# Causal attention and gated feed-forward block with two normalisations, eight sequences

A Trainium2 kernel in raw Bass, and a series of changes to it. Each change is traced through the code, then its result is given.

The kernel walks 320 units: eight sequences, four head groups each, ten units per group. The tensor engine forms the scores twice. The first pass fills `mx_ps` 18 units ahead, and the vector engine reduces each row to its maximum in `m_max`; the pool engine splits these into `m_part`, the vector engine transposes them into `m_turn`, and the sync engine copies them into rows of `q_st`, so that the second pass into `ex_ps` already holds the maximum and can be exponentiated. Transposes, projections and feed-forward products share the bank `sh_ps` at the units named in the five schedule tables, ordered by `sh_full` and `sh_read`. All ordering between engines is by explicit semaphore counts, and the last sequence finishes in a tail worked in two halves.

## The inputs

The reference program's inputs, by name, type and shape:

~~~text
L0_attn_x: float32 [8, 512, 128]
L0_attn_w_attn: float32 [128, 384]
L0_attn_b_attn: float32 [384]
L0_attn_w_proj: float32 [128, 128]
L0_attn_b_proj: float32 [128]
L0_ffn_W_r: float32 [128, 128]
L0_ffn_W_k: float32 [128, 128]
L0_ffn_W_v: float32 [128, 128]
L0_ffn_mu_r: float32 [128]
L0_ffn_mu_k: float32 [128]
~~~

## The kernel

This version passes the check below. Parts that the changes do not touch are left out, as marked.

~~~python
from contextlib import ExitStack
import concourse.bass as bass
from concourse import mybir
F32 = mybir.dt.float32
BF16 = mybir.dt.bfloat16
U32 = mybir.dt.uint32
ALU = mybir.AluOpType
ACT = mybir.ActivationFunctionType
P = 128
NB, T, C = 8, 512, 128
NH = 16
HD = C // NH
NT = T // P
HG = 4
SLOTS = NH // HG
SCALE = float(HD) ** -0.5
EPS = 1e-5
LOWEST = -3.4e38
MASKED = -1e30
Q_PARTS = (0, 0, 0, 1, 1, 2)
K_PARTS = (0, 1, 2, 0, 1, 0)
BANDS = 8
MAX_BAND, MAX_STEP = len(Q_PARTS), 32
PAIRS = SLOTS // 2
SIDES = 2
STACKED = NH // SIDES
VW = 32
PCOL = (0, 512, 1024, 896)
PW = 1280
def fills(whole, halves, shared, first):
    sides = (first, 1 - first)
    return [(s, [(2 * s + p, t) for t in tiles]) for tiles in (whole, halves) for p in range(HG // 2) for s in sides] + \
        [(s, [(2 * s + p, shared) for p in range(HG // 2)]) for s in sides]
EX_FILLS = fills((0,), (1, 3), 2, 0)
MX_FILLS = fills((3,), (2, 0), 1, 1)
EX_UNITS, MX_UNITS = len(EX_FILLS), len(MX_FILLS)
ZERO_AFTER = ((0, 4), (1, 8), (3, 8), (2, 10))
PV_ORDER = [t for t, _ in ZERO_AFTER]
STEPS = MX_UNITS
GROUPS = NB * SLOTS
UNITS = GROUPS * STEPS
PER_SEQ = SLOTS * STEPS
LEAD = 18
TURN_AT = 0
PV_AT = {1: 0, 3: 1, 6: 2, 8: 3}
ROW_DMAS = P // 32
PE_AT = {'xT': 2, 'q': 5, 'k': 8, 'v': 13, 'proj': 16, 'x1T': 29, 'kT': 33, 'r': 36, 'kv': 39}
ACT_AT = {'xT': 3, 'q': 5, 'q_full': 5, 'k': 8, 'k_full': 10, 'q_mid': 10, 'v': 13, 'k_mid': 14, 'norm2': 7, 'norm2b': 19, 'norm1': 22, 'norm1b': 23, 'share0': 29, 'share1': 29, 'share2': 30, 'share3': 30, 'kT': 33, 'r': 36}
DVE_AT = {'aggregates2': 2, 'rows1': 7, 'rden1': 8, 'ynT': 13, 'add1': 16, 'stats1': 18, 'stats1b': 17, 'aggregates1': 18, 'rows0': 28, 'rden0': 35, 'gated': 39, 'stats2': 1}
POOL_AT = {'deviations2': 4, 'q_rest': 4, 'k_rest': 11, 'q_low': 11, 'yn1': 9, 'k_low': 15, 'residual': 36, 'deviations1': 17, 'mix1': 27, 'mix0': 31, 'yn0': 39, 'squares': 34, 'add2': 37}
SP_AT = {'q_high': 2, 'k_high': 2, 'q_mid': 2, 'q_low': 7, 'k_mid': 13, 'k_low': 13, 'store': 18, 'x_res': 25, 'x_in': 33}
MX_BANKS, EX_BANKS = 3, 3
def head_of(g, h):
    return h * SLOTS + g
def side_of(g, h):
    s, p = divmod(h, HG // 2)
    return slice(s * P // SIDES, (s + 1) * P // SIDES), g * (HG // 2) + p
def maxima_group(unit):
    group, u = divmod(unit + LEAD, STEPS)
    return group if u == STEPS - 1 and group < GROUPS else None
def turned_group(unit):
    group, u = divmod(unit + LEAD, STEPS)
    return group - 1 if u == TURN_AT and 0 < group <= GROUPS else None
def place(unit):
    return unit // PER_SEQ, unit // STEPS, unit % STEPS
SHARED_ORDER = sorted(PE_AT, key=PE_AT.get)
HEAD_ORDER = "xT q k v wT bp".split()
def shared_uses():
    n, at = 0, {}
# ... lines 70 to 80 left out
SHARED_USES = shared_uses()
def wait(eng, sem, value):
    if value > 0:
        eng.wait_ge(sem, value)
def block_kernel(nc, x, w_attn, b_attn, w_proj, b_proj, W_r, W_k, W_v, mu_r, mu_k, out):
    with ExitStack() as ctx:
        def sb(name, shape, dt=F32):
            return ctx.enter_context(nc.sbuf_tensor(name, shape, dt))
        def sem(name):
            return ctx.enter_context(nc.semaphore(name))
        ident = sb("ident", [P, P])
        mask_wide = sb("mask_wide", [P, T])
        neg_one = sb("neg_one", [2 * NH, T], BF16)
        zero_b = sb("zero_b", [2 * NH, T], BF16)
        w_in = sb("w_in", [P, 3 * C])
        w_q = sb("w_q", [P, C])
        w_k = sb("w_k", [P, C])
        w_o = sb("w_o", [P, C])
# ... lines 99 to 147 left out
        def bank_of(name):
            return ctx.enter_context(nc.psum_tensor(name, [P, T], F32))
        mx_ps = [bank_of(f"mx_ps{i}") for i in range(MX_BANKS)]
        ex_ps = [bank_of(f"ex_ps{i}") for i in range(EX_BANKS)]
        pv_ps = bank_of("pv_ps")
        sh_ps = bank_of("sh_ps")
        w_in_loaded, w_loaded = sem("w_in_loaded"), sem("w_loaded")
        b_q_loaded, b_k_loaded, vecs_loaded = sem("b_q_loaded"), sem("b_k_loaded"), sem("vecs_loaded")
        xin_loaded = [sem(f"xin_loaded{i}") for i in range(2)]
        xres_loaded = [sem(f"xres_loaded{i}") for i in range(2)]
        ident_ready, row_consts = sem("ident_ready"), sem("row_consts")
        q_zeroed, k_zeroed = sem("q_zeroed"), sem("k_zeroed")
        vals_ready, small_consts = sem("vals_ready"), sem("small_consts")
        mask_ready = sem("mask_ready")
        w_qk_ready, b_v_ready, mu_ready = sem("w_qk_ready"), sem("b_v_ready"), sem("mu_ready")
        ones_stacked = [sem(f"ones_stacked{i}") for i in range(2)]
        q_stacked, k_stacked = sem("q_stacked"), sem("k_stacked")
        rows_stacked = sem("rows_stacked")
        mx_full, mx_read = sem("mx_full"), sem("mx_read")
        ex_full, exp_done = sem("ex_full"), sem("exp_done")
        m_hi, m_parts, m_turned = sem("m_hi"), sem("m_parts"), sem("m_turned")
        causal = sem("causal")
        pv_done, rows_done, rden_done = sem("pv_done"), sem("rows_done"), sem("rden_done")
        yn_done, ynT_done = sem("yn_done"), sem("ynT_done")
        sh_full, sh_read = sem("sh_full"), sem("sh_read")
        high = [sem("q_high"), sem("k_high")]
        rest_done = [sem("q_rest_done"), sem("k_rest_done")]
        mid = [sem("q_mid"), sem("k_mid")]
        low = [sem("q_low"), sem("k_low")]
        xres_ready = sem("xres_ready")
# ... lines 178 to 196 left out
        Q_DMAS = 16 * (len(Q_PARTS) + 1)
        K_DMAS = 16 * len(K_PARTS)
        ROWS_STACKED = 16 * ROW_DMAS
        def has_prev(b):
            return b >= 1
        def has_next(b):
            return b <= NB - 2
        def wait_full(eng, name, b):
            wait(eng, sh_full, SHARED_USES[b, name])
        def wait_read(eng, name, b):
            wait(eng, sh_read, SHARED_USES[b, name])
        def load_bias(eng, bias, i, loaded):
            for side in range(SIDES):
                for p in range(HG // 2):
                    first = side * P // SIDES
                    heads = b_attn[i * C + first + p * SLOTS * HD:i * C + first + (p + 1) * SLOTS * HD]
                    eng.dma_start(bias[first + p:first + P // SIDES:HG // 2, :], heads.rearrange("(g d a) -> d g a", d=HD, a=1),
                                  allow_slow_non_contiguous=True).then_inc(loaded, 16)
        def stack_part(eng, which, part, b):
            st, part_of, stacked = ((q_st[b % 2], q_part, q_stacked), (k_st[b % 2], k_part, k_stacked))[which]
            wait(eng, (high, mid, low)[part][which], b + 1)
            for band, band_part in enumerate((Q_PARTS, K_PARTS)[which]):
                if band_part == part:
                    eng.dma_start(st[band::BANDS, :, :], part_of[:, part, :]).then_inc(stacked, 16)
# ... lines 221 to 223 left out
        HALF = T // 2
# ... lines 225 to 230 left out
        def _(sp):
            def clear_rows(b):
                wait(sp, exp_done, (b - 1) * PER_SEQ)
                sp.dma_start(q_st[b % 2][MAX_BAND::MAX_STEP, :, :], zero_b[:, :]).then_inc(q_stacked, 16)
            def stack_maxima(group):
                b, g = divmod(group, SLOTS)
                wait(sp, m_turned, group + 1)
                rows = q_st[b % 2][MAX_BAND::MAX_STEP, 2 * g:2 * g + 2, :].rearrange("j p (t a r) -> j (p t) a r", t=NT, r=32)
                for a in range(ROW_DMAS):
                    sp.dma_start(rows[:, :, a, :], m_turn[group % 2][a * 32:(a + 1) * 32, :]).then_inc(rows_stacked, 16)
            def store(b):
                wait(sp, o_done, b * NT + NT)
                sp.dma_start(out_d[b], o_sb[:, :, :]).then_inc(stored, 16)
            sp.dma_start(x_in[0][:, :, :], x_d[0]).then_inc(xin_loaded[0], 16)
            load_bias(sp, b_q, 0, b_q_loaded)
            sp.wait_ge(row_consts, 2)
# ... lines 247 to 257 left out
            sp.dma_start(b_o[:, :], b_proj.partition_broadcast(P)).then_inc(vecs_loaded, 16)
            for i, m in enumerate((mu_r, mu_k)):
                sp.dma_start(mu[i][:, :], m.rearrange("(p a) -> p a", a=1)).then_inc(vecs_loaded, 16)
            sp.dma_start(x_in[1][:, :, :], x_d[1]).then_inc(xin_loaded[1], 16)
            sp.wait_ge(k_zeroed, 2)
            sp.dma_start(k_st[1][MAX_BAND::MAX_STEP, :, :], neg_one[:, :]).then_inc(ones_stacked[1], 16)
            sp.wait_ge(q_zeroed, 3)
            for unit in range(-LEAD, 0):
                if turned_group(unit) is not None:
                    stack_maxima(turned_group(unit))
            for unit in range(UNITS):
                b, at = divmod(unit, PER_SEQ)
                if turned_group(unit) is not None:
                    stack_maxima(turned_group(unit))
                if has_next(b):
                    if at == SP_AT["q_high"]:
                        clear_rows(b + 1)
                        stack_part(sp, 0, 0, b + 1)
                    if at == SP_AT["k_high"]:
                        stack_part(sp, 1, 0, b + 1)
                    if at == SP_AT["q_mid"]:
                        stack_part(sp, 0, 1, b + 1)
                    if at == SP_AT["q_low"]:
# ... lines 281 to 287 left out
                if at == SP_AT["x_res"]:
                    if b >= 2:
                        wait_read(sp, "proj", b - 1)
                    sp.dma_start(x_res[b % 2][:, :, :], x_d[b]).then_inc(xres_loaded[b % 2], 16)
                if at == SP_AT["x_in"] and b + 2 < NB:
                    wait_read(sp, "xT", b - 1)
                    sp.dma_start(x_in[b % 2][:, :, :], x_d[b + 2]).then_inc(xin_loaded[b % 2], 16)
            store(NB - 2)
            for half in range(2):
# ... lines 297 to 302 left out
        def _(pe):
            mm = pe.matmul
            def free_bank(name, b):
                wait(pe, sh_read, SHARED_USES[b, name] - 1)
            def transpose4(name, b, src):
                free_bank(name, b)
                for t in range(NT):
                    last = pe.transpose(sh_ps[:, t * P:(t + 1) * P], src(t), ident[:, :])
                last.then_inc(sh_full, 1)
            def product4(name, b, lhs, rhs):
                free_bank(name, b)
                for t in range(NT):
                    last = mm(sh_ps[:, t * P:(t + 1) * P], lhs[:, t * P:(t + 1) * P], rhs, start=True, stop=True)
                last.then_inc(sh_full, 1)
            def product(name, b, lhs, rhs):
                free_bank(name, b)
                mm(sh_ps[:, :], lhs, rhs, start=True, stop=True).then_inc(sh_full, 1)
            def x_transposed(step_b, b):
                wait(pe, xin_loaded[b % 2], (b // 2 + 1) * 16)
                transpose4("xT", step_b, lambda t: x_in[b % 2][:, t, :])
            def queries(step_b):
                wait_read(pe, "xT", step_b)
                product("q", step_b, w_q[:, :], xT[:, :])
            def keys(step_b):
                product("k", step_b, w_k[:, :], xT[:, :])
            def values(step_b):
                product4("v", step_b, xT, w_in[:, 2 * C:3 * C])
            def maxima(unit):
                b, group, u = place(unit)
                if unit % PER_SEQ == 0:
                    wait(pe, q_stacked, b * Q_DMAS + Q_DMAS)
                    wait(pe, k_stacked, b * K_DMAS + K_DMAS)
                wait(pe, mx_read, unit - MX_BANKS + 1)
                ps, at = mx_ps[unit % MX_BANKS], 0
                for h, t in MX_FILLS[u][1]:
# ... lines 338 to 342 left out
            def logits(unit):
                b, group, u = place(unit)
                if u == 0:
                    wait(pe, rows_stacked, (group + 1) * ROWS_STACKED)
                wait(pe, exp_done, unit - EX_BANKS + 1)
                ps, at = ex_ps[unit % EX_BANKS], 0
                for h, t in EX_FILLS[u][1]:
                    n, (side, slot) = T - t * P, side_of(group % SLOTS, h)
                    last = mm(ps[:, at:at + n], k_st[b % 2][side, slot, t * P:(t + 1) * P], q_st[b % 2][side, slot, t * P:T],
                              start=True, stop=True)
                    at += n
                last.then_inc(ex_full, 1)
            def weighted_values(group, t):
                b, g = divmod(group, SLOTS)
                wait(pe, causal, group * NT + PV_ORDER.index(t) + 1)
                if t == 0 and g % 2 == 0:
                    wait(pe, rows_done, group // 2)
                if t == 0 and g == 0:
                    wait_read(pe, "v", b - 1)
                for h in range(HG):
                    last = mm(pv_ps[h * VW:(h + 1) * VW, t * P:T], vals[b % 2][:, t, head_of(g, h), :],
                              probs[group % 2][:, h, PCOL[t]:PCOL[t] + T - t * P],
                              start=(t == 0 and g % 2 == 0), stop=(t == PV_ORDER[-1] and g % 2 == 1),
                              skip_group_check=True)
                if t == PV_ORDER[-1]:
                    last.then_inc(pv_done, 1)
            def project(step_b, b):
                wait(pe, ynT_done, b + 1)
                product4("proj", step_b, ynT, w_o[:, :])
            def x1_transposed(step_b, b):
                wait(pe, x1_done, b * NT + NT)
                transpose4("x1T", step_b, lambda t: x1[:, t, :])
            def ffn_in(step_b, b):
                wait(pe, mixed, b * 2 + 1)
                product("kT", step_b, w_ffnT[:, 1, :], mixT[1][:, :])
            def ffn_gate(step_b, b):
                wait(pe, mixed, b * 2 + 2)
                product4("r", step_b, mixT[0], w_ffnT[:, 0, :])
            def ffn_out(step_b, b):
                wait(pe, kact_done, b + 1)
                product4("kv", step_b, kact, w_ffnT[:, 2, :])
            pe.wait_ge(ident_ready, 2)
            x_transposed(-1, 0)
            pe.wait_ge(w_qk_ready, 4)
            queries(-1)
            keys(-1)
            values(-1)
            pe.wait_ge(ones_stacked[0], 16)
            for unit in range(LEAD):
# ... lines 392 to 398 left out
                if unit == LEAD - 5:
                    pe.wait_ge(b_v_ready, 1)
                    free_bank("bp", -1)
                    mm(sh_ps[:, 0:C], b_v_wide[:, :], w_o[:, :], start=True, stop=True).then_inc(sh_full, 1)
            pe.wait_ge(ones_stacked[1], 16)
            for unit in range(UNITS):
# ... lines 405 to 419 left out
                if has_prev(b):
# ... lines 421 to 426 left out
                    if at == PE_AT["r"]:
                        ffn_gate(b, b - 1)
                    if at == PE_AT["kv"]:
                        ffn_out(b, b - 1)
            last_b = NB - 1
            for t in PV_ORDER:
                weighted_values(GROUPS - 1, t)
            for half in range(2):
                pe.wait_ge(ynT_half, half + 1)
                for t in half_tiles(half):
                    last = mm(proj_ps[half][:, in_bank(t)], ynT[:, t * P:(t + 1) * P], w_o[:, :], start=True, stop=True)
                last.then_inc(proj_half, 1)
            for half in range(2):
                pe.wait_ge(x1_done, last_b * NT + half_tiles(half).stop)
                for t in half_tiles(half):
                    last = pe.transpose(x1T_ps[half][:, in_bank(t)], x1[:, t, :], ident[:, :])
                last.then_inc(x1T_half, 1)
            for half in range(2):
                cols = half_cols(half)
                pe.wait_ge(mixed_half, 2 * half + 1)
                mm(kT_ps[half][:, 0:HALF], w_ffnT[:, 1, :], mixT[1][:, cols], start=True, stop=True
                   ).then_inc(kT_half, 1)
                pe.wait_ge(mixed_half, 2 * half + 2)
                for t in half_tiles(half):
                    last = mm(r_ps[half][:, in_bank(t)], mixT[0][:, t * P:(t + 1) * P], w_ffnT[:, 0, :],
                              start=True, stop=True)
                last.then_inc(r_half, 1)
            for half in range(2):
                pe.wait_ge(kact_half, half + 1)
                for t in half_tiles(half):
                    last = mm(kv_ps[half][:, in_bank(t)], kact[:, t * P:(t + 1) * P], w_ffnT[:, 2, :],
                              start=True, stop=True)
                last.then_inc(kv_half, 1)
        @block.scalar
        def _(act):
            def copy(name, b, dst, cols=T):
                wait_full(act, name, b)
                act.activation(dst, sh_ps[0:dst.shape[0], 0:cols], ACT.Copy).then_inc(sh_read, 1)
            def exps(unit):
                b, group, u = place(unit)
# ... lines 467 to 478 left out
            def highs(i, step_b, b):
                name, part, _, _, bias = q_and_k[i]
                wait(act, (q_stacked, k_stacked)[i], b * (Q_DMAS, K_DMAS)[i])
                wait_full(act, name, step_b)
                act.activation(part[:, 0, :], sh_ps[:, :], ACT.Identity, bias=bias[:, 0:1]).then_inc(high[i], 1)
            def fulls(i, step_b, b):
                name, _, full, _, bias = q_and_k[i]
                wait(act, rest_done[i], b - 1)
                act.activation(full[:, :], sh_ps[:, :], ACT.Identity, bias=bias[:, 0:1]).then_inc(sh_read, 1)
            def mids(i, step_b, b):
                name, part, _, rest, _ = q_and_k[i]
                if b == 0:
                    wait_read(act, name, step_b)
                else:
                    wait(act, rest_done[i], b)
                act.activation(part[:, 1, :], rest[:, :], ACT.Copy).then_inc(mid[i], 1)
            def values(step_b, b):
                wait(act, pv_done, b * SLOTS - SLOTS)
                wait_full(act, "v", step_b)
                dst = vals[b % 2][:, :, :, :].rearrange("p t (i s) w -> p (t i) s w", s=2)
                src = sh_ps[:, :].rearrange("p (i s d) -> p i s d", s=2, d=HD)
                for s in range(2):
                    last = act.activation(dst[:, :, s, s * HD:(s + 1) * HD], src[:, :, s, :], ACT.Copy)
                last.then_inc(sh_read, 1)
            def attention_normed(b, tiles):
                wait(act, h2_done, b)
                wait(act, shift_ready[0], b + 1)
                for t in tiles:
                    act.activation(x1[:, t, :], h1[:, t, :], ACT.Identity, scale=rstd[0][:, t:t + 1],
                                   bias=shift[0][:, t:t + 1]).then_inc(x1_done, 1)
            def share(i, step_b, b):
                wait(act, mixed, b * 2)
                wait_full(act, "x1T", step_b)
                m = 1 - i // 2
                if i % 2 == 0:
                    act.activation(mix_cur[m][:, :], sh_ps[:, :], ACT.Copy, scale=mu[m][:, 0:1])
                else:
                    act.activation(mix_prev[m][:, 1:T], sh_ps[:, 0:T - 1], ACT.Copy, scale=mu_rest[m][:, 0:1]
                                   ).then_inc(key_shares if i == 1 else sh_read, 1)
            def ffn_normed(b, tiles):
                wait(act, stored, b * 16)
                wait(act, shift_ready[1], b + 1)
                for t in tiles:
                    act.activation(o_sb[:, t, :], h2[:, t, :], ACT.Identity, scale=rstd[1][:, t:t + 1],
                                   bias=shift[1][:, t:t + 1]).then_inc(o_done, 1)
            def rectify(step_b):
                wait_full(act, "kT", step_b)
                act.activation(relu[:, :], sh_ps[:, :], ACT.Relu).then_inc(sh_read, 1)
            def gates(step_b):
                wait_full(act, "r", step_b)
                act.activation(gate[:, :, :], sh_ps[:, :].rearrange("p (t c) -> p t c", t=NT), ACT.Tanh, scale=0.5
                               ).then_inc(sh_read, 1)
# ... lines 531 to 546 left out
            act.activation(w_ffnT[:, 0:2, :].rearrange("p w c -> p (w c)"), sh_ps[:, 0:2 * C], ACT.Copy)
            act.activation(w_ffnT[:, 2, :], sh_ps[:, 2 * C:3 * C], ACT.Copy, scale=0.5).then_inc(sh_read, 1)
            act.wait_ge(vals_ready, 6)
            act.wait_ge(mu_ready, 2)
# ... lines 551 to 584 left out
            for half in range(2):
                first, n = (1, HALF) if half == 0 else (HALF + 1, HALF - 1)
                act.wait_ge(x1T_half, half + 1)
                for i in (1, 0):
                    act.activation(mix_prev[i][:, first:first + n], x1T_ps[half][:, 0:n], ACT.Copy,
                                   scale=mu_rest[i][:, 0:1]).then_inc(prev_half, 1)
            for half in range(2):
                tiles, cols = half_tiles(half), half_cols(half)
                act.wait_ge(kT_half, half + 1)
                act.activation(relu[:, cols], kT_ps[half][:, 0:HALF], ACT.Relu).then_inc(relu_half, 1)
                act.wait_ge(r_half, half + 1)
                act.activation(gate[:, tiles.start:tiles.stop, :],
                               r_ps[half][:, 0:HALF].rearrange("p (t c) -> p t c", c=C), ACT.Tanh, scale=0.5
                               ).then_inc(gate_half, 1)
        @block.vector
        def _(dve):
            def reduce_maxima(unit):
                _, group, u = place(unit)
                if u == 0:
                    wait(dve, m_parts, group - 1)
                wait(dve, mx_full, unit + 1)
                at = 0
                for h, t in MX_FILLS[u][1]:
                    n = (t + 1) * P
                    last = dve.tensor_tensor_reduce(
                        out=masked[unit % len(masked)][:, at:at + n], in0=mx_ps[unit % MX_BANKS][:, at:at + n],
                        in1=mask_wide[:, T - n:T], op0=ALU.add, op1=ALU.max, scale=1.0, scalar=LOWEST,
                        accum_out=m_max[group % 2][:, h, t:t + 1])
                    at += n
                last.then_inc(mx_read, 1)
            def turn_maxima(group):
                wait(dve, m_parts, group + 1)
                wait(dve, rows_stacked, (group - 1) * ROWS_STACKED)
                dve.transpose(m_turn[group % 2][:, :], m_part[:, :, :, :].rearrange("p s a i -> p (s a i)")
                              ).then_inc(m_turned, 1)
            def rows_back(b, j):
                wait(dve, pv_done, b * SLOTS + 2 * j + 2)
                wait(dve, yn_done, 2 * b + j)
                dve.transpose(y_rows[:, :, :].rearrange("p a w -> p (a w)"), pv_ps[:, :]).then_inc(rows_done, 1)
            def denominators(b, j):
                wait(dve, rows_done, 2 * b + j + 1)
                dve.reciprocal(rden[:, :, :], y_rows[:, :, 2 * HD:2 * HD + 2]).then_inc(rden_done, 1)
            def channels_back(step_b, b):
                wait(dve, yn_done, 2 * b + 2)
                if b:
                    wait_full(dve, "proj", step_b - 1)
                dve.transpose(ynT[:, :], yn[:, :, :, :, :].rearrange("p a j s d -> p (a j s d)")).then_inc(ynT_done, 1)
            def statistics(i, b, src, tiles):
                for t in tiles:
                    dve.bn_stats(stats[i][:, t, :], src[:, t, :]).then_inc(bn[i], 1)
            def aggregates(i, b):
                wait(dve, rstd_ready[i], b)
                wait(dve, bn[i], b * NT + NT)
                for t in range(NT):
                    dve.bn_aggr(mv[i][:, t, :], stats[i][:, t, :]).then_inc(mean_var[i], 1)
            def attention_added(step_b, b):
                wait(dve, xres_ready, b + 1)
                wait(dve, x1_done, b * NT)
                wait_full(dve, "proj", step_b)
                dve.tensor_tensor(h1[:, :, :], sh_ps[:, :].rearrange("p (t c) -> p t c", t=NT), x_res[b % 2][:, :, :],
                                  ALU.add).then_inc(sh_read, 1)
            def attention_statistics(step_b, b, tiles=range(NT)):
                wait_read(dve, "proj", step_b)
                statistics(0, b, h1, tiles)
            def ffn_gated(step_b, b):
                wait(dve, h2_done, b)
                wait_full(dve, "kv", step_b)
                wait_read(dve, "r", step_b)
                dve.scalar_tensor_tensor(out=gated[:, :, :], in0=gate[:, :, :], scalar=1.0,
                                         in1=sh_ps[:, :].rearrange("p (t c) -> p t c", t=NT),
                                         op0=ALU.add, op1=ALU.mult).then_inc(sh_read, 1)
            def ffn_statistics(b):
                wait(dve, h2_done, b + 1)
                statistics(1, b, h2, range(NT))
            q_and_k = (("q", q_part, q_rest, b_q), ("k", k_part, k_rest, b_k))
            def first_rests(i):
                name, part, rest, bias = q_and_k[i]
                dve.wait_ge(high[i], 1)
                wait_full(dve, name, -1)
                dve.scalar_tensor_tensor(out=rest[:, :], in0=sh_ps[:, :], scalar=bias[:, 0:1], in1=part[:, 0, :],
                                         op0=ALU.add, op1=ALU.subtract).then_inc(sh_read, 1)
            def first_lows(i):
                _, part, rest, _ = q_and_k[i]
                dve.wait_ge(mid[i], 1)
                dve.tensor_tensor(part[:, 2, :], rest[:, :], part[:, 1, :], ALU.subtract).then_inc(low[i], 1)
            dve.memset(q_st[0][:, 0:STACKED // 2, :].bitcast(U32), 0).then_inc(q_zeroed, 1)
            dve.wait_ge(w_in_loaded, 16)
            for i, w in enumerate((w_q, w_k)):
                for side in range(SIDES):
                    half = slice(side * C // SIDES, (side + 1) * C // SIDES)
                    dve.tensor_copy(w[:, half].rearrange("p (d g i) -> p d g i", d=HD, g=SLOTS),
                                    w_in[:, i * C:(i + 1) * C][:, half].rearrange("p (i g d) -> p d g i", d=HD, g=SLOTS)
                                    ).then_inc(w_qk_ready, 1)
            dve.memset(q_st[0][:, STACKED // 2:STACKED, :].bitcast(U32), 0).then_inc(q_zeroed, 1)
            dve.wait_ge(b_q_loaded, 64)
            first_rests(0)
            first_lows(0)
            dve.wait_ge(b_k_loaded, 64)
            first_rests(1)
            first_lows(1)
            dve.memset(q_st[1][:, :, :].bitcast(U32), 0).then_inc(q_zeroed, 1)
            dve.wait_ge(mask_ready, 2)
            for unit in range(LEAD):
                reduce_maxima(unit)
                if turned_group(unit - LEAD) is not None:
                    turn_maxima(turned_group(unit - LEAD))
                if unit == LEAD - 9:
                    dve.wait_ge(vecs_loaded, 64)
                    dve.tensor_copy(b_v_wide[:, :], b_v[:, 0:1].to_broadcast([P, P])).then_inc(b_v_ready, 1)
                    for i in range(2):
                        dve.tensor_scalar(mu_rest[i][:, :], mu[i][:, :], -1.0, 1.0, ALU.mult, ALU.add).then_inc(mu_ready, 1)
                if unit == LEAD - 3:
                    wait_full(dve, "bp", -1)
                    dve.tensor_tensor(b_out[:, :], sh_ps[:, 0:C], b_o[:, :], ALU.add).then_inc(sh_read, 1)
            for unit in range(UNITS):
                if unit + LEAD < UNITS:
                    reduce_maxima(unit + LEAD)
                if turned_group(unit) is not None:
                    turn_maxima(turned_group(unit))
                b, at = divmod(unit, PER_SEQ)
                if at == DVE_AT["rows0"]:
                    rows_back(b, 0)
                if at == DVE_AT["rden0"]:
                    denominators(b, 0)
                if b >= 2 and at == DVE_AT["stats2"]:
                    ffn_statistics(b - 2)
                if b >= 2 and at == DVE_AT["aggregates2"]:
# ... lines 712 to 731 left out
            aggregates(1, last_b - 1)
            dve.wait_ge(pv_done, GROUPS)
            dve.wait_ge(yn_done, 2 * NB - 1)
            for half in range(2):
# ... lines 736 to 741 left out
            for half in range(2):
                here = half_blocks(half)
                dve.wait_ge(rden_half, half + 1)
                dve.tensor_tensor(yn[:, here, 1, :, :], y_rows[:, here, 0:2 * HD].rearrange("p a (s d) -> p a s d", s=2),
                                  rden[:, here, :].unsqueeze(3).to_broadcast([P, T // 64, 2, HD]), ALU.mult
                                  ).then_inc(yn_half, 1)
            wait_full(dve, "proj", last_b)
            for half in range(2):
                dve.wait_ge(yn_half, half + 1)
                dve.transpose(ynT[:, half_cols(half)], yn[:, half_blocks(half), :, :, :].rearrange("p a j s d -> p (a j s d)")
                              ).then_inc(ynT_half, 1)
            def sum_statistics(i, half, total, total_done):
                tiles = half_tiles(half)
                dve.wait_ge(total_done, half + 1)
                for t in tiles:
                    dve.bn_stats(stats[i][:, t, :], total[:, t, :]).then_inc(bn[i], 1)
                dve.wait_ge(bn[i], last_b * NT + tiles.stop)
                for t in tiles:
                    dve.bn_aggr(mv[i][:, t, :], stats[i][:, t, :]).then_inc(mean_var[i], 1)
            def half_normed(i, half, total, dst, done):
                dve.wait_ge(rstd_ready[i], last_b + half + 1)
                for t in half_tiles(half):
                    dve.tensor_scalar(dst[:, t, :], total[:, t, :], mv[i][:, t, 0:1], rstd[i][:, t:t + 1],
                                      ALU.subtract, ALU.mult).then_inc(done, 1)
            dve.wait_ge(xres_ready, NB)
            dve.wait_ge(x1_done, last_b * NT)
            dve.wait_ge(rstd_ready[0], last_b)
            for half in range(2):
                tiles = half_tiles(half)
                dve.wait_ge(proj_half, half + 1)
                dve.tensor_tensor(h1[:, tiles.start:tiles.stop, :],
                                  proj_ps[half][:, 0:HALF].rearrange("p (t c) -> p t c", c=C),
                                  x_res[last_b % 2][:, tiles.start:tiles.stop, :], ALU.add).then_inc(h1_half, 1)
                sum_statistics(0, half, h1, h1_half)
            dve.wait_ge(h2_done, last_b)
            for half in range(2):
                half_normed(0, half, h1, x1, x1_done)
            dve.wait_ge(rstd_ready[1], last_b)
            for half in range(2):
                dve.wait_ge(prev_half, 2 * half + 2)
                cols = half_cols(half)
                for i in (1, 0):
                    dve.scalar_tensor_tensor(out=mixT[i][:, cols], in0=x1T_ps[half][:, 0:HALF], scalar=mu[i][:, 0:1],
                                             in1=mix_prev[i][:, cols], op0=ALU.mult, op1=ALU.add
                                             ).then_inc(mixed_half, 1)
            for half in range(2):
                cols = half_cols(half)
                dve.wait_ge(relu_half, half + 1)
                dve.tensor_tensor(kact[:, cols], relu[:, cols], relu[:, cols], ALU.mult).then_inc(kact_half, 1)
            dve.wait_ge(o_done, last_b * NT)
            for half in range(2):
# ... lines 793 to 799 left out
                dve.wait_ge(gated_half, half + 1)
                dve.tensor_tensor(h2[:, here, :], gated[:, here, :], x1[:, here, :], ALU.add).then_inc(h2_half, 1)
                sum_statistics(1, half, h2, h2_half)
            dve.wait_ge(stored, 16 * last_b)
# ... lines 804 to 806 left out
        def _(pool):
            def zero_behind(group, t):
                after = dict(ZERO_AFTER)[t]
                wait(pool, exp_done, group * EX_UNITS + after)
                blocks = probs[group % 2][:, :, PCOL[t]:PCOL[t] + P]
                pool.affine_select(out=blocks, in_=blocks, compare_op=ALU.is_ge, fill=0.0, base=0,
                                   pattern=[[0, HG], [1, P]], channel_multiplier=-1).then_inc(causal, 1)
            def split_maxima(group):
                sides = m_max[group % 2][:, :, :].rearrange("p (s i) t -> p s (i t)", s=SIDES)
                wait(pool, mx_read, (group + 1) * MX_UNITS)
                wait(pool, m_turned, group)
                pool.tensor_copy(m_part[:, :, 0, :], sides).then_inc(m_hi, 1)
                wait(pool, m_hi, group + 1)
                pool.tensor_tensor(m_part[:, :, 1, :], sides, m_part[:, :, 0, :], ALU.subtract).then_inc(m_parts, 1)
            q_and_k = (("q", q_part, q_full, q_rest), ("k", k_part, k_full, k_rest))
            def rests(i, step_b, b):
                name, part, full, rest = q_and_k[i]
                wait(pool, high[i], b + 1)
                wait(pool, mid[i], b)
                wait(pool, low[i], b)
                wait_read(pool, name, step_b)
                pool.tensor_tensor(rest[:, :], full[:, :], part[:, 0, :], ALU.subtract).then_inc(rest_done[i], 1)
            def lows(i, b):
                _, part, _, rest = q_and_k[i]
                wait(pool, mid[i], b + 1)
                pool.tensor_tensor(part[:, 2, :], rest[:, :], part[:, 1, :], ALU.subtract).then_inc(low[i], 1)
            def normalise(b, j):
                wait(pool, rden_done, 2 * b + j + 1)
                if j == 0:
                    wait(pool, ynT_done, b)
                pool.tensor_tensor(yn[:, :, j, :, :], y_rows[:, :, 0:2 * HD].rearrange("p a (s d) -> p a s d", s=2),
                                   rden[:, :, :].unsqueeze(3).to_broadcast([P, T // 32, 2, HD]), ALU.mult
                                   ).then_inc(yn_done, 1)
            def residual_biased(b):
                wait(pool, xres_loaded[b % 2], (b // 2 + 1) * 16)
                pool.tensor_tensor(x_res[b % 2][:, :, :], x_res[b % 2][:, :, :],
                                   b_out[:, :].unsqueeze(1).to_broadcast([P, NT, C]), ALU.add).then_inc(xres_ready, 1)
            def deviations(i, b):
                wait(pool, mean_var[i], b * NT + NT)
                wait(pool, (x1_done, o_done)[i], b * NT)
                pool.tensor_scalar(var_eps[i][:, :], mv[i][:, :, 1], EPS, None, ALU.add).then_inc(var_ready[i], 1)
                pool.tensor_scalar(neg_mean[i][:, :], mv[i][:, :, 0], -1.0, None, ALU.mult).then_inc(neg_mean_ready[i], 1)
                wait(pool, var_ready[i], b + 1)
                pool.tensor_tensor(rstd[i][:, :], var_eps[i][:, :], exponent[:, :], ALU.pow).then_inc(rstd_ready[i], 1)
                wait(pool, neg_mean_ready[i], b + 1)
                wait(pool, rstd_ready[i], b + 1)
                pool.tensor_tensor(shift[i][:, :], neg_mean[i][:, :], rstd[i][:, :], ALU.mult).then_inc(shift_ready[i], 1)
            def mix(i, step_b, b):
                if i == 1:
                    wait(pool, key_shares, b + 1)
                else:
                    wait_read(pool, "x1T", step_b)
                if has_prev(b):
                    wait_full(pool, ("r", "kT")[i], step_b - 1)
                pool.tensor_tensor(mixT[i][:, :], mix_cur[i][:, :], mix_prev[i][:, :], ALU.add).then_inc(mixed, 1)
            def squares(step_b):
                wait_read(pool, "kT", step_b)
                pool.tensor_tensor(kact[:, :], relu[:, :], relu[:, :], ALU.mult).then_inc(kact_done, 1)
            def ffn_added(step_b, b):
                wait_read(pool, "kv", step_b)
                wait(pool, x1_done, b * NT + NT)
                wait(pool, o_done, b * NT)
                wait(pool, bn[1], b * NT)
                pool.tensor_tensor(h2[:, :, :], gated[:, :, :], x1[:, :, :], ALU.add).then_inc(h2_done, 1)
            def values_prepared(i):
                pool.memset(vals[i][:, :, :, :], 0.0).then_inc(vals_ready, 1)
                pool.wait_ge(vals_ready, 3 * i + 1)
                dst = vals[i][:, :, :, :].rearrange("p t (i s) w -> p (t i) s w", s=2)
                for s in range(2):
                    pool.memset(dst[:, :, s, 2 * HD + s:2 * HD + s + 1], 1.0).then_inc(vals_ready, 1)
# ... lines 877 to 881 left out
            pool.memset(zero_b[:, :], 0.0).then_inc(row_consts, 1)
            pool.memset(k_st[0][:, :, :].bitcast(U32), 0).then_inc(k_zeroed, 1)
            pool.memset(mask_wide[:, :], 0.0).then_inc(mask_ready, 1)
            pool.wait_ge(mask_ready, 1)
            pool.affine_select(out=mask_wide[:, T - P:T], in_=mask_wide[:, T - P:T], compare_op=ALU.is_ge,
                               fill=MASKED, base=0, pattern=[[-1, P]], channel_multiplier=1).then_inc(mask_ready, 1)
            values_prepared(0)
            pool.memset(k_st[1][:, :, :].bitcast(U32), 0).then_inc(k_zeroed, 1)
            values_prepared(1)
            pool.memset(exponent[:, :], -0.5).then_inc(small_consts, 1)
            for i in range(2):
                pool.memset(mix_prev[i][:, 0:1], 0.0).then_inc(small_consts, 1)
            pool.wait_ge(small_consts, 3)
            for unit in range(-LEAD, 0):
                if maxima_group(unit) is not None:
                    split_maxima(maxima_group(unit))
            wait_read(pool, "bp", -1)
            for unit in range(UNITS):
                b, at = divmod(unit, PER_SEQ)
                group, u = divmod(unit, STEPS)
                if maxima_group(unit) is not None:
                    split_maxima(maxima_group(unit))
                for t, after in ZERO_AFTER:
                    if u == after - 1:
                        zero_behind(group, t)
                if at == POOL_AT["residual"]:
                    residual_biased(b)
                if at == POOL_AT["yn0"]:
                    normalise(b, 0)
                if at == POOL_AT["deviations2"] and b >= 2:
# ... lines 912 to 943 left out
_INS = ["L0_attn_x", "L0_attn_w_attn", "L0_attn_b_attn", "L0_attn_w_proj", "L0_attn_b_proj",
        "L0_ffn_W_r", "L0_ffn_W_k", "L0_ffn_W_v", "L0_ffn_mu_r", "L0_ffn_mu_k"]
def kernel(**inputs):
# ... lines 947 to 952 left out
    for name in _INS:
        a = _np.ascontiguousarray(inputs[name])
        arrays[f"in_{name}_dram"] = a
        args.append(nc.dram_tensor(f"in_{name}_dram", a.shape, _mybir.dt.from_np(a.dtype), kind="ExternalInput").ap())
    shape = inputs["L0_attn_x"].shape
    args.append(nc.dram_tensor("out_0_dram", shape, _mybir.dt.float32, kind="ExternalOutput").ap())
# ... lines 959 to 962 left out
~~~

## The check

Each version is built for the chip and then run in the instruction-level simulator with its race detector on. The run must end, and the outputs must be finite and agree with the reference within bounds. A version can fail by a data race (a PSUM bank conflict among them), a semaphore race, a deadlock, NaN or inf, wrong values, a read of memory that it has not written, or a refusal by the build. The simulator fills memory that was never written with NaN and refuses most reads of bytes that still belong to an earlier tile.

## Change 1, to the kernel above

~~~diff
--- before.py
+++ after.py
@@ -686,8 +686,6 @@
             dve.wait_ge(mask_ready, 2)
             for unit in range(LEAD):
                 reduce_maxima(unit)
-                if turned_group(unit - LEAD) is not None:
-                    turn_maxima(turned_group(unit - LEAD))
                 if unit == LEAD - 9:
                     dve.wait_ge(vecs_loaded, 64)
                     dve.tensor_copy(b_v_wide[:, :], b_v[:, 0:1].to_broadcast([P, P])).then_inc(b_v_ready, 1)
~~~

The change removes the call to `turn_maxima` from the vector engine's lead-in loop, leaving the one in the main loop. Two things are to be checked: whether `m_turned` still reaches every count that `stack_maxima` and `split_maxima` wait for, and whether the half of `m_turn` that `stack_maxima` copies for the first group has been written by then.

`turn_maxima` holds the only `.then_inc(m_turned, 1)`. `turned_group` names group 0 at unit -8, in the lead-in, and group 1 at unit 2 of the main loop. With the lead-in call gone, the first increment is left to group 1. `stack_maxima(0)` waits for `m_turned` 1, and `logits(0)` waits for `rows_stacked` 64, which only that stack supplies. The tensor engine stops there, so `ex_full` never receives its first count.

The vector engine reaches unit 2's turn only past `reduce_maxima(18)`, `(19)` and `(20)`, which want `mx_full` 19, 20 and 21. The lead-in makes 18, and the tensor engine is held in unit 0. The circle is closed: turn, `mx_full`, `logits(0)`, `rows_stacked`, `m_turned`. A second lies behind it: `turn_maxima(1)` waits for `m_parts` 2, while `split_maxima(1)` waits for `m_turned` 1.

For group 0 the copied half is `m_turn[0]`, which nothing writes before group 2. Its copy is never issued, because its wait never passes, so the kernel hangs before unwritten bytes are read.

Verdict: it deadlocks.

Result: the version deadlocked.

~~~text
DeadlockException: Deadlock detected!
simulate(): machine quiescent with 36 timeline(s) still parked — deadlock:
  core 0 I-3193: parked on SemWait { wait: SyncWait { sync_type: semaphore, id: 126, ant_name: Some("ex_full"), wait_mode: sem_ge_imm, wait_value: Some(1), wait_reg: None }, receive_overhead_ns: 8 }
  core 0 I-3195: parked on DeviceAcquire { device: Engine { engine: Activation, component: WAIT_STAGE }, role: OTHER, parts: DeviceParts { mask: 65535, mode: 0 } }
  core 0 I-3197: parked on DeviceAcquire { device: Engine { engine: Activation, component: WAIT_STAGE }, role: OTHER, parts: DeviceParts { mask: 65535, mode: 0 } }
  core 0 I-3199: parked on DeviceAcquire { device: Engine { engine: Activation, component: WAIT_STAGE }, role: OTHER, parts: DeviceParts { mask: 65535, mode: 0 } }
[cut]
~~~

## Change 2, to the kernel above

This one passes the check and is taken as given; a later change starts from it.

~~~diff
--- before.py
+++ after.py
@@ -55,12 +55,6 @@
 def side_of(g, h):
     s, p = divmod(h, HG // 2)
     return slice(s * P // SIDES, (s + 1) * P // SIDES), g * (HG // 2) + p
-def maxima_group(unit):
-    group, u = divmod(unit + LEAD, STEPS)
-    return group if u == STEPS - 1 and group < GROUPS else None
-def turned_group(unit):
-    group, u = divmod(unit + LEAD, STEPS)
-    return group - 1 if u == TURN_AT and 0 < group <= GROUPS else None
 def place(unit):
     return unit // PER_SEQ, unit // STEPS, unit % STEPS
 SHARED_ORDER = sorted(PE_AT, key=PE_AT.get)
@@ -165,7 +159,7 @@
         rows_stacked = sem("rows_stacked")
         mx_full, mx_read = sem("mx_full"), sem("mx_read")
         ex_full, exp_done = sem("ex_full"), sem("exp_done")
-        m_hi, m_parts, m_turned = sem("m_hi"), sem("m_parts"), sem("m_turned")
+        m_hi, m_lo, m_turned = sem("m_hi"), sem("m_lo"), sem("m_turned")
         causal = sem("causal")
         pv_done, rows_done, rden_done = sem("pv_done"), sem("rows_done"), sem("rden_done")
         yn_done, ynT_done = sem("yn_done"), sem("ynT_done")
@@ -262,13 +256,12 @@
             sp.wait_ge(k_zeroed, 2)
             sp.dma_start(k_st[1][MAX_BAND::MAX_STEP, :, :], neg_one[:, :]).then_inc(ones_stacked[1], 16)
             sp.wait_ge(q_zeroed, 3)
-            for unit in range(-LEAD, 0):
-                if turned_group(unit) is not None:
-                    stack_maxima(turned_group(unit))
+            for group in range(LEAD // STEPS):
+                stack_maxima(group)
             for unit in range(UNITS):
                 b, at = divmod(unit, PER_SEQ)
-                if turned_group(unit) is not None:
-                    stack_maxima(turned_group(unit))
+                if (unit + LEAD) % STEPS == 0 and (unit + LEAD) // STEPS <= GROUPS and unit:
+                    stack_maxima((unit + LEAD) // STEPS - 1)
                 if has_next(b):
                     if at == SP_AT["q_high"]:
                         clear_rows(b + 1)
@@ -600,8 +593,6 @@
         def _(dve):
             def reduce_maxima(unit):
                 _, group, u = place(unit)
-                if u == 0:
-                    wait(dve, m_parts, group - 1)
                 wait(dve, mx_full, unit + 1)
                 at = 0
                 for h, t in MX_FILLS[u][1]:
@@ -612,8 +603,16 @@
                         accum_out=m_max[group % 2][:, h, t:t + 1])
                     at += n
                 last.then_inc(mx_read, 1)
-            def turn_maxima(group):
-                wait(dve, m_parts, group + 1)
+                if u == MX_UNITS - 1:
+                    max_parts(group)
+            def max_parts(group):
+                sides = m_max[group % 2][:, :, :].rearrange("p (s i) t -> p s (i t)", s=SIDES)
+                wait(dve, mx_read, (group + 1) * MX_UNITS)
+                wait(dve, m_turned, group)
+                dve.tensor_copy(m_part[:, :, 0, :], sides).then_inc(m_hi, 1)
+                wait(dve, m_hi, group + 1)
+                dve.tensor_tensor(m_part[:, :, 1, :], sides, m_part[:, :, 0, :], ALU.subtract).then_inc(m_lo, 1)
+                wait(dve, m_lo, group + 1)
                 wait(dve, rows_stacked, (group - 1) * ROWS_STACKED)
                 dve.transpose(m_turn[group % 2][:, :], m_part[:, :, :, :].rearrange("p s a i -> p (s a i)")
                               ).then_inc(m_turned, 1)
@@ -686,8 +685,6 @@
             dve.wait_ge(mask_ready, 2)
             for unit in range(LEAD):
                 reduce_maxima(unit)
-                if turned_group(unit - LEAD) is not None:
-                    turn_maxima(turned_group(unit - LEAD))
                 if unit == LEAD - 9:
                     dve.wait_ge(vecs_loaded, 64)
                     dve.tensor_copy(b_v_wide[:, :], b_v[:, 0:1].to_broadcast([P, P])).then_inc(b_v_ready, 1)
@@ -699,8 +696,6 @@
             for unit in range(UNITS):
                 if unit + LEAD < UNITS:
                     reduce_maxima(unit + LEAD)
-                if turned_group(unit) is not None:
-                    turn_maxima(turned_group(unit))
                 b, at = divmod(unit, PER_SEQ)
                 if at == DVE_AT["rows0"]:
                     rows_back(b, 0)
@@ -811,13 +806,6 @@
                 blocks = probs[group % 2][:, :, PCOL[t]:PCOL[t] + P]
                 pool.affine_select(out=blocks, in_=blocks, compare_op=ALU.is_ge, fill=0.0, base=0,
                                    pattern=[[0, HG], [1, P]], channel_multiplier=-1).then_inc(causal, 1)
-            def split_maxima(group):
-                sides = m_max[group % 2][:, :, :].rearrange("p (s i) t -> p s (i t)", s=SIDES)
-                wait(pool, mx_read, (group + 1) * MX_UNITS)
-                wait(pool, m_turned, group)
-                pool.tensor_copy(m_part[:, :, 0, :], sides).then_inc(m_hi, 1)
-                wait(pool, m_hi, group + 1)
-                pool.tensor_tensor(m_part[:, :, 1, :], sides, m_part[:, :, 0, :], ALU.subtract).then_inc(m_parts, 1)
             q_and_k = (("q", q_part, q_full, q_rest), ("k", k_part, k_full, k_rest))
             def rests(i, step_b, b):
                 name, part, full, rest = q_and_k[i]
@@ -892,15 +880,10 @@
             for i in range(2):
                 pool.memset(mix_prev[i][:, 0:1], 0.0).then_inc(small_consts, 1)
             pool.wait_ge(small_consts, 3)
-            for unit in range(-LEAD, 0):
-                if maxima_group(unit) is not None:
-                    split_maxima(maxima_group(unit))
             wait_read(pool, "bp", -1)
             for unit in range(UNITS):
                 b, at = divmod(unit, PER_SEQ)
                 group, u = divmod(unit, STEPS)
-                if maxima_group(unit) is not None:
-                    split_maxima(maxima_group(unit))
                 for t, after in ZERO_AFTER:
                     if u == after - 1:
                         zero_behind(group, t)
~~~

## Change 3, on top of change 2

This one passes the check and is taken as given; later changes start from it.

~~~diff
--- before.py
+++ after.py
@@ -55,6 +55,12 @@
 def side_of(g, h):
     s, p = divmod(h, HG // 2)
     return slice(s * P // SIDES, (s + 1) * P // SIDES), g * (HG // 2) + p
+def maxima_group(unit):
+    group, u = divmod(unit + LEAD, STEPS)
+    return group if u == STEPS - 1 and group < GROUPS else None
+def turned_group(unit):
+    group, u = divmod(unit + LEAD, STEPS)
+    return group - 1 if u == TURN_AT and 0 < group <= GROUPS else None
 def place(unit):
     return unit // PER_SEQ, unit // STEPS, unit % STEPS
 SHARED_ORDER = sorted(PE_AT, key=PE_AT.get)
@@ -83,6 +89,7 @@
         def sem(name):
             return ctx.enter_context(nc.semaphore(name))
         ident = sb("ident", [P, P])
+        idle = sb("idle", [P, T], BF16)
         mask_wide = sb("mask_wide", [P, T])
         neg_one = sb("neg_one", [2 * NH, T], BF16)
         zero_b = sb("zero_b", [2 * NH, T], BF16)
@@ -149,6 +156,7 @@
         b_q_loaded, b_k_loaded, vecs_loaded = sem("b_q_loaded"), sem("b_k_loaded"), sem("vecs_loaded")
         xin_loaded = [sem(f"xin_loaded{i}") for i in range(2)]
         xres_loaded = [sem(f"xres_loaded{i}") for i in range(2)]
+        idle_ready = sem("idle_ready")
         ident_ready, row_consts = sem("ident_ready"), sem("row_consts")
         q_zeroed, k_zeroed = sem("q_zeroed"), sem("k_zeroed")
         vals_ready, small_consts = sem("vals_ready"), sem("small_consts")
@@ -359,6 +367,9 @@
                               skip_group_check=True)
                 if t == PV_ORDER[-1]:
                     last.then_inc(pv_done, 1)
+            def turn_idle(times):
+                for _ in range(times):
+                    mm(ex_ps[2][:, :], idle[:, 0:P], idle[:, :], start=True, stop=True)
             def project(step_b, b):
                 wait(pe, ynT_done, b + 1)
                 product4("proj", step_b, ynT, w_o[:, :])
@@ -374,6 +385,7 @@
             def ffn_out(step_b, b):
                 wait(pe, kact_done, b + 1)
                 product4("kv", step_b, kact, w_ffnT[:, 2, :])
+            pe.wait_ge(idle_ready, 1)
             pe.wait_ge(ident_ready, 2)
             x_transposed(-1, 0)
             pe.wait_ge(w_qk_ready, 4)
@@ -424,32 +436,41 @@
             last_b = NB - 1
             for t in PV_ORDER:
                 weighted_values(GROUPS - 1, t)
+            turn_idle(5)
             for half in range(2):
                 pe.wait_ge(ynT_half, half + 1)
                 for t in half_tiles(half):
                     last = mm(proj_ps[half][:, in_bank(t)], ynT[:, t * P:(t + 1) * P], w_o[:, :], start=True, stop=True)
                 last.then_inc(proj_half, 1)
+            turn_idle(9)
             for half in range(2):
                 pe.wait_ge(x1_done, last_b * NT + half_tiles(half).stop)
                 for t in half_tiles(half):
                     last = pe.transpose(x1T_ps[half][:, in_bank(t)], x1[:, t, :], ident[:, :])
                 last.then_inc(x1T_half, 1)
-            for half in range(2):
-                cols = half_cols(half)
+            def tail_ffn_in(half):
                 pe.wait_ge(mixed_half, 2 * half + 1)
-                mm(kT_ps[half][:, 0:HALF], w_ffnT[:, 1, :], mixT[1][:, cols], start=True, stop=True
+                mm(kT_ps[half][:, 0:HALF], w_ffnT[:, 1, :], mixT[1][:, half_cols(half)], start=True, stop=True
                    ).then_inc(kT_half, 1)
+            def tail_gate(half):
                 pe.wait_ge(mixed_half, 2 * half + 2)
                 for t in half_tiles(half):
                     last = mm(r_ps[half][:, in_bank(t)], mixT[0][:, t * P:(t + 1) * P], w_ffnT[:, 0, :],
                               start=True, stop=True)
                 last.then_inc(r_half, 1)
-            for half in range(2):
+            def tail_ffn_out(half):
                 pe.wait_ge(kact_half, half + 1)
                 for t in half_tiles(half):
                     last = mm(kv_ps[half][:, in_bank(t)], kact[:, t * P:(t + 1) * P], w_ffnT[:, 2, :],
                               start=True, stop=True)
                 last.then_inc(kv_half, 1)
+            turn_idle(2)
+            tail_ffn_in(0)
+            tail_gate(0)
+            tail_ffn_in(1)
+            tail_ffn_out(0)
+            tail_gate(1)
+            tail_ffn_out(1)
         @block.scalar
         def _(act):
             def copy(name, b, dst, cols=T):
@@ -666,6 +687,7 @@
                 _, part, rest, _ = q_and_k[i]
                 dve.wait_ge(mid[i], 1)
                 dve.tensor_tensor(part[:, 2, :], rest[:, :], part[:, 1, :], ALU.subtract).then_inc(low[i], 1)
+            dve.memset(idle[:, :].bitcast(U32), 0).then_inc(idle_ready, 1)
             dve.memset(q_st[0][:, 0:STACKED // 2, :].bitcast(U32), 0).then_inc(q_zeroed, 1)
             dve.wait_ge(w_in_loaded, 16)
             for i, w in enumerate((w_q, w_k)):
~~~

## Change 4, on top of change 3

~~~diff
--- before.py
+++ after.py
@@ -41,26 +41,20 @@
 UNITS = GROUPS * STEPS
 PER_SEQ = SLOTS * STEPS
 LEAD = 18
-TURN_AT = 0
 PV_AT = {1: 0, 3: 1, 6: 2, 8: 3}
 ROW_DMAS = P // 32
-PE_AT = {'xT': 2, 'q': 5, 'k': 8, 'v': 13, 'proj': 16, 'x1T': 29, 'kT': 33, 'r': 36, 'kv': 39}
-ACT_AT = {'xT': 3, 'q': 5, 'q_full': 5, 'k': 8, 'k_full': 10, 'q_mid': 10, 'v': 13, 'k_mid': 14, 'norm2': 7, 'norm2b': 19, 'norm1': 22, 'norm1b': 23, 'share0': 29, 'share1': 29, 'share2': 30, 'share3': 30, 'kT': 33, 'r': 36}
-DVE_AT = {'aggregates2': 2, 'rows1': 7, 'rden1': 8, 'ynT': 13, 'add1': 16, 'stats1': 18, 'stats1b': 17, 'aggregates1': 18, 'rows0': 28, 'rden0': 35, 'gated': 39, 'stats2': 1}
-POOL_AT = {'deviations2': 4, 'q_rest': 4, 'k_rest': 11, 'q_low': 11, 'yn1': 9, 'k_low': 15, 'residual': 36, 'deviations1': 17, 'mix1': 27, 'mix0': 31, 'yn0': 39, 'squares': 34, 'add2': 37}
-SP_AT = {'q_high': 2, 'k_high': 2, 'q_mid': 2, 'q_low': 7, 'k_mid': 13, 'k_low': 13, 'store': 18, 'x_res': 25, 'x_in': 33}
+PE_AT = {"xT": 0, "q": 2, "k": 9, "v": 12, "proj": 16, "x1T": 27, "kT": 33, "r": 37, "kv": 39}
+ACT_AT = {"xT": 0, "q": 2, "q_full": 6, "k": 9, "k_full": 9, "q_mid": 10, "v": 12, "k_mid": 14, "norm2": 7, "norm2b": 13, "norm1": 23, "norm1b": 25, "share0": 27, "share1": 29, "share2": 30, "share3": 30, "kT": 34,
+          "r": 36}
+DVE_AT = {"aggregates2": 3, "rows1": 8, "rden1": 10, "ynT": 13, "add1": 16, "stats1": 18, "stats1b": 18, "aggregates1": 18, "rows0": 28, "rden0": 31, "gated": 39, "stats2": 2}
+POOL_AT = {"deviations2": 2, "q_rest": 4, "k_rest": 9, "q_low": 11, "yn1": 8, "k_low": 13, "residual": 36, "deviations1": 21, "mix1": 29, "mix0": 30, "yn0": 30, "squares": 35, "add2": 38}
+SP_AT = {"q_high": 6, "k_high": 9, "q_mid": 11, "q_low": 12, "k_mid": 14, "k_low": 14, "store": 15, "x_res": 2, "x_in": 20}
 MX_BANKS, EX_BANKS = 3, 3
 def head_of(g, h):
     return h * SLOTS + g
 def side_of(g, h):
     s, p = divmod(h, HG // 2)
     return slice(s * P // SIDES, (s + 1) * P // SIDES), g * (HG // 2) + p
-def maxima_group(unit):
-    group, u = divmod(unit + LEAD, STEPS)
-    return group if u == STEPS - 1 and group < GROUPS else None
-def turned_group(unit):
-    group, u = divmod(unit + LEAD, STEPS)
-    return group - 1 if u == TURN_AT and 0 < group <= GROUPS else None
 def place(unit):
     return unit // PER_SEQ, unit // STEPS, unit % STEPS
 SHARED_ORDER = sorted(PE_AT, key=PE_AT.get)
@@ -385,7 +379,6 @@
             def ffn_out(step_b, b):
                 wait(pe, kact_done, b + 1)
                 product4("kv", step_b, kact, w_ffnT[:, 2, :])
-            pe.wait_ge(idle_ready, 1)
             pe.wait_ge(ident_ready, 2)
             x_transposed(-1, 0)
             pe.wait_ge(w_qk_ready, 4)
@@ -436,7 +429,6 @@
             last_b = NB - 1
             for t in PV_ORDER:
                 weighted_values(GROUPS - 1, t)
-            turn_idle(5)
             for half in range(2):
                 pe.wait_ge(ynT_half, half + 1)
                 for t in half_tiles(half):
~~~

The change replaces the five engine schedule tables, deletes unused helpers, and drops the tensor engine's `idle_ready` wait and the first `turn_idle` call. Two things are to be checked: whether the `memset` of `idle` is ordered before the remaining `turn_idle` reads through other semaphores, and whether the new unit numbers, such as "r" in `PE_AT` and `ACT_AT`, leave no cycle of waits.

`dve.memset(idle[:, :].bitcast(U32), 0)` is the vector engine's first instruction. The Trainium skill's PSUM page calls that queue strict FIFO, with updates firing on completion. `turn_idle(9)` and `turn_idle(2)` come after `pe.wait_ge(ynT_half, half + 1)`, whose increments are transposes behind the vector engine's whole main loop. The zeros are therefore in place. The dropped `turn_idle(5)` carried no increment.

Both versions of `PE_AT` sort as xT, q, k, v, proj, x1T, kT, r, kv, so the users of `sh_ps` keep their order. The scalar engine's "r" at 36 waits for a matmul at 37. To get there, `logits` wants `exp_done` 35, "mix0" stands at 30 and the kT read at 34, all ahead of that wait.

The pool waits on higher numbers six times: "deviations2" 2 on 3, "q_rest" 4 on 6, "yn1" 8 on 10, "k_low" 13 on 14, "yn0" 30 on 31, "add2" 38 on 39. What those need back lies lower: "k_mid" needs "k_rest" at 9, kv needs "squares" at 35. No circle closes.

Verdict: it passes the check.

Result: the version passed the check.

## Change 5, on top of change 3

~~~diff
--- before.py
+++ after.py
@@ -41,26 +41,20 @@
 UNITS = GROUPS * STEPS
 PER_SEQ = SLOTS * STEPS
 LEAD = 18
-TURN_AT = 0
 PV_AT = {1: 0, 3: 1, 6: 2, 8: 3}
 ROW_DMAS = P // 32
-PE_AT = {'xT': 2, 'q': 5, 'k': 8, 'v': 13, 'proj': 16, 'x1T': 29, 'kT': 33, 'r': 36, 'kv': 39}
-ACT_AT = {'xT': 3, 'q': 5, 'q_full': 5, 'k': 8, 'k_full': 10, 'q_mid': 10, 'v': 13, 'k_mid': 14, 'norm2': 7, 'norm2b': 19, 'norm1': 22, 'norm1b': 23, 'share0': 29, 'share1': 29, 'share2': 30, 'share3': 30, 'kT': 33, 'r': 36}
-DVE_AT = {'aggregates2': 2, 'rows1': 7, 'rden1': 8, 'ynT': 13, 'add1': 16, 'stats1': 18, 'stats1b': 17, 'aggregates1': 18, 'rows0': 28, 'rden0': 35, 'gated': 39, 'stats2': 1}
-POOL_AT = {'deviations2': 4, 'q_rest': 4, 'k_rest': 11, 'q_low': 11, 'yn1': 9, 'k_low': 15, 'residual': 36, 'deviations1': 17, 'mix1': 27, 'mix0': 31, 'yn0': 39, 'squares': 34, 'add2': 37}
-SP_AT = {'q_high': 2, 'k_high': 2, 'q_mid': 2, 'q_low': 7, 'k_mid': 13, 'k_low': 13, 'store': 18, 'x_res': 25, 'x_in': 33}
+PE_AT = {"xT": 0, "q": 2, "k": 9, "v": 12, "proj": 16, "x1T": 27, "kT": 33, "r": 37, "kv": 39}
+ACT_AT = {"xT": 0, "q": 2, "q_full": 6, "k": 9, "k_full": 9, "q_mid": 10, "v": 12, "k_mid": 14, "norm2": 7, "norm2b": 13, "norm1": 23, "norm1b": 25, "share0": 27, "share1": 29, "share2": 30, "share3": 30, "kT": 34,
+          "r": 36}
+DVE_AT = {"aggregates2": 3, "rows1": 8, "rden1": 10, "ynT": 13, "add1": 16, "stats1": 18, "stats1b": 18, "aggregates1": 18, "rows0": 28, "rden0": 31, "gated": 39, "stats2": 2}
+POOL_AT = {"deviations2": 2, "q_rest": 4, "k_rest": 9, "q_low": 11, "yn1": 8, "k_low": 13, "residual": 36, "deviations1": 21, "mix1": 29, "mix0": 30, "yn0": 30, "squares": 35, "add2": 38}
+SP_AT = {"q_high": 6, "k_high": 9, "q_mid": 11, "q_low": 12, "k_mid": 14, "k_low": 14, "store": 15, "x_res": 2, "x_in": 20}
 MX_BANKS, EX_BANKS = 3, 3
 def head_of(g, h):
     return h * SLOTS + g
 def side_of(g, h):
     s, p = divmod(h, HG // 2)
     return slice(s * P // SIDES, (s + 1) * P // SIDES), g * (HG // 2) + p
-def maxima_group(unit):
-    group, u = divmod(unit + LEAD, STEPS)
-    return group if u == STEPS - 1 and group < GROUPS else None
-def turned_group(unit):
-    group, u = divmod(unit + LEAD, STEPS)
-    return group - 1 if u == TURN_AT and 0 < group <= GROUPS else None
 def place(unit):
     return unit // PER_SEQ, unit // STEPS, unit % STEPS
 SHARED_ORDER = sorted(PE_AT, key=PE_AT.get)
@@ -795,9 +789,9 @@
                 half_normed(0, half, h1, x1, x1_done)
             dve.wait_ge(rstd_ready[1], last_b)
             for half in range(2):
-                dve.wait_ge(prev_half, 2 * half + 2)
                 cols = half_cols(half)
-                for i in (1, 0):
+                for n, i in enumerate((1, 0)):
+                    dve.wait_ge(prev_half, 2 * half + n + 1)
                     dve.scalar_tensor_tensor(out=mixT[i][:, cols], in0=x1T_ps[half][:, 0:HALF], scalar=mu[i][:, 0:1],
                                              in1=mix_prev[i][:, cols], op0=ALU.mult, op1=ALU.add
                                              ).then_inc(mixed_half, 1)
~~~

The change replaces the five engine schedule tables, deletes unused helpers, and waits on `prev_half` before each tail mix instead of once per half. Two things are to be checked: whether each `prev_half` count implies that the `mix_prev[i]` columns about to be read are written, and whether the new unit numbers leave every wait on `sh_full` and `sh_read` reachable across engines.

In the scalar engine's tail, each half writes `mix_prev[1]` and then `mix_prev[0]`, each with `.then_inc(prev_half, 1)`. Counts 1 and 2 are half 0, counts 3 and 4 half 1. The new wait, `2 * half + n + 1`, follows the same order, and half 0 reaches column 256, so the `mix_prev[i]` columns are written when read.

Both versions of `PE_AT` sort the shared-bank users alike. The newly reversed pair, "r" at 36 against 37, is met, since `logits` at 37 wants only `exp_done` 35.

The bank decides. Both activations of a half read `x1T_ps[half]`, and so does the vector engine's `in0=x1T_ps[half][:, 0:HALF]`, all on 128 partitions. At `prev_half` 1 only the first activation is finished; the second, into `mix_prev[0]`, can still be reading `x1T_ps[0]` while the mix for `mixT[1]` reads it. Nothing orders these two. The Trainium skill's PSUM page makes two engines on one bank and quadrant a collision, reads against reads included, so a chip is harmed too. Half 1 repeats the fault at count 3, later.

Verdict: it fails with a data race.

Result: the version failed with a data race.

~~~text
PsumBankConflict: PSUM bank conflict (core 0): DVE READ(mx_ps0) and the earlier Activation READ(mx_ps0) both use PSUM bank 0, partitions 0-31, and nothing orders them: the earlier instruction is Activation instruction #503 and engine DVE is only synchronized with Activation instructions through #502. Two engines may not access one 2048-byte PSUM bank within the same 32-partition quadrant at the same time, reads included and whether or not their bytes overlap (here partitions 0-127 on Activation and 0-127 on DVE): the bank is one single-ported RAM per partition and the hardware does not arbitrate. On trn2 the NEFF runs to completion and NRT reports TRAINIUM_NC_ERROR_TYPE_PSUM_COLLISION (NRT_EXEC_COMPLETED_WITH_ERR, code 1004), a colliding read can return corrupted data and a colliding Activation or DVE write is mostly dropped; measured for every pairing of a PE write, an Activation read or write and a DVE read or write in one block, clean across quadrants and across banks. Order the two with a semaphore wait, or put them on different banks. (neuron-cc's scheduler fences such pairs, in a pass concourse does not run; Tile serializes the accesses to each PSUM bank.)
[cut]
~~~
